# A change to a kernel

A Trainium2 kernel in raw Bass. Each change is traced through the code before it is run; then its result is given, and at the end why.

## The inputs

From the reference program:

~~~python
kernel_name = 'mk_gnn_preln_d4_gnn_r16_04ef42'
~~~

The reference program's inputs, by name, type and shape:

~~~text
x: float32 [3125, 64]
src: int32 [100000]
dst: int32 [100000]
edge_attr_64: float32 [100000, 64]
L0_gnn_Wl: float32 [64, 64]
L0_gnn_Wr: float32 [64, 64]
L0_gnn_att: float32 [1, 4, 16]
L0_gnn_W1: float32 [64, 128]
L0_gnn_b1: float32 [64]
L0_gnn_W2: float32 [64, 64]
L0_gnn_b2: float32 [64]
L1_gnn_W1: float32 [192, 64]
L1_gnn_b1: float32 [64]
L1_gnn_W2: float32 [192, 64]
L1_gnn_b2: float32 [64]
L2_gnn_W: float32 [64, 128]
L2_gnn_b: float32 [64]
L3_gnn_W_att: float32 [64, 512]
L3_gnn_att_src: float32 [8, 64]
L3_gnn_att_dst: float32 [8, 64]
L3_gnn_bias_att: float32 [64]
L3_gnn_W1: float32 [64, 128]
L3_gnn_b1: float32 [128]
L3_gnn_W2: float32 [128, 64]
L3_gnn_b2: float32 [64]
L3_gnn_ln1_g: float32 [64]
L3_gnn_ln1_b: float32 [64]
L3_gnn_ln2_g: float32 [64]
L3_gnn_ln2_b: float32 [64]
~~~

## The kernel

This version passes the check below. Parts that the changes do not touch are left out, as marked.

~~~python
import concourse.bass as bass
from concourse import mybir
from contextlib import ExitStack
import numpy as np
N, D, E = 3125, 64, 100000
P = 128
NC = -(-N // P)
NF = N // P
NR = N - NF * P
NP = NC * P
EP = 125
EC = E // EP
GT = 8
NG = E // (GT * P) + NC
NT = NG * GT
assert NG % 4 == 2 and NG <= P
NG0 = 2 * NG
SG = EC // (2 * GT)
HT = GT // 2
SR = NG // 4
ST = EC // (4 * HT) - SR
MID = (NG - 10) // 4
assert MID >= ST + 2 and (SR + ST) * 4 * HT == EC
REC = D + 2
EPS, SLOPE = 1e-5, 0.2
PM, DENC = 256, 448
VA = 5
BIG = 1e30
H0, H3 = 4, 8
LG = 11
SW = 1 << LG
KEYOFF = 13 << 20
KEYINF = (NC << 20) + P
BT = 16
NB = 93
MT = NB * BT
CJ = NC + 3
NFIL = NC * CJ
KP = 80
assert E // P + NC * NC + 3 * NC <= MT
def build(nc, t, out):
    F, I, U, BF = mybir.dt.float32, mybir.dt.int32, mybir.dt.uint32, mybir.dt.bfloat16
    ALU, ACT, AX = mybir.AluOpType, mybir.ActivationFunctionType, mybir.AxisListType.X
    ctx = ExitStack()
    with ctx:
        def sb(name, shape, dt=F):
            return ctx.enter_context(nc.sbuf_tensor(name, shape, dt))
        def ps(name, shape):
            return ctx.enter_context(nc.psum_tensor(name, shape, F))
        def sem(name):
            return ctx.enter_context(nc.semaphore(name))
        rec = nc.dram_tensor("rec_dram", (P * NT, REC), F).ap()
        recv = rec.rearrange("(p t) f -> p t f", p=P)
        slist = nc.dram_tensor("slist_dram", (P * NT, 2), F).ap()
        slv = slist.rearrange("(p t) f -> p t f", p=P)
        tab = [nc.dram_tensor(f"tab{k}_dram", (NP, w), F).ap() for k, w in ((0, D), (1, D + H3))]
        mt = nc.dram_tensor("mt_dram", (NB, P, BT * P), BF).ap()
# ... lines 58 to 70 left out
        jtab = sb("jtab", [1, MT], I)
# ... lines 72 to 75 left out
        arena = sb("arena", [P, 13312])
        arena2 = sb("arena2", [P, 6628])
        def cols(k, dt=F):
            v = arena[0:EP, k * EC:(k + 1) * EC]
            return v if dt == F else v.bitcast(dt)
# ... lines 81 to 84 left out
        slot = [cols(8), cols(9)]
# ... lines 86 to 94 left out
        at = [H3 * D]
        def under_V3(parts, *shape):
            size = int(np.prod(shape))
            at[0] += size
            names = "abc"[:len(shape)]
            return V3f[0:parts, at[0] - size:at[0]].rearrange(f"p ({' '.join(names)}) -> p {' '.join(names)}", **dict(zip(names, shape)))
# ... lines 101 to 113 left out
        G = sb("G", [P, 4, GT, D + H3])
# ... lines 115 to 133 left out
        V0 = sb("V0", [P, 2, GT, H0, D // H0 + 1])
        junk = sb("junk", [P, 2, GT * P], BF)
        ohf_ = oh[:].rearrange("p r t n -> p (r t n)")
        SB_ = [G[:].rearrange("p r t f -> p (r t f)")[:, 0:SW], ohf_[:, 0:SW]]
        bkoh = ohf_.bitcast(BF)[0:EP, :].rearrange("p (q f) -> p q f", q=2)[:, :, 0:2 * KP * NC].rearrange("p q (l c b) -> p q l c b", l=2, b=NC)
        KI = ohf_[:, 0:MT].bitcast(I)
        KI2 = ohf_[:, SW:SW + MT].bitcast(I)
        SL = G[:].rearrange("p r t f -> p (r t f)").bitcast(BF)[:, 0:MT]
        DL = G[:].rearrange("p r t f -> p (r t f)").bitcast(BF)[:, MT:2 * MT]
        mst = ohf_.bitcast(BF)[:, 2 * SW:4 * SW].rearrange("p (q f) -> p q f", q=2)
        Dg = junk[0:NC].rearrange("p q f -> p (q f)").bitcast(F)[:, 0:NFIL]
        kfm_i = arena2[:, 2200:2200 + NFIL].bitcast(I)
        itab = arena2[0:1, 2112:2112 + MT // 4].bitcast(I)
        kfm = arena2[:, 2200:2200 + NFIL]
        mring = ohf_.bitcast(BF).rearrange("p (r t n) -> p r t n", r=4, n=P)
        hsp = V3f.bitcast(BF)[:, 0:NC * 3 * D]
        hspv = hsp.rearrange("p (c k d) -> p c k d", k=3, d=D)
        X = sb("X", [P, NC, D])
        Hn = sb("Hn", [P, NC, D])
        M = sb("M", [P, NC * H3])
        AS = sb("AS", [P, NC, 2 * H3])
        Dn = arena2[:, 0:NC * H3]
        rden, rden0 = (arena2[:, k * NC * H3:(k + 1) * NC * H3].rearrange("p (c h) -> p c h", h=H3) for k in (2, 3))
        b1c0 = sb("b1c0", [D, 1]); b1c3 = sb("b1c3", [2 * D, 1])
        st = sb("st", [P, 4, NC])
        invdeg = sb("invdeg", [P, NC])
        hasin = sb("hasin", [P, NC])
        nbr_r = sb("nbr_r", [P, NC, D])
        deg = sb("deg", [P, NC])
        def area(k, n=1):
            return arena[:, k * NC * D:(k + n) * NC * D]
        GL = area(0).rearrange("p (c d) -> p c d", d=D)
        GR = area(3).rearrange("p (c d) -> p c d", d=D)
        NRT = area(1, 2)[0:D, :]
        CAT = area(4, 2).rearrange("p (c d) -> p c d", d=2 * D)
        T = area(6, 2)
        XC = arena2[:, 3328:3328 + NC * D].rearrange("p (c d) -> p c d", d=D)
        SQ = arena2[:, 3328 + NC * D:3328 + 2 * NC * D].rearrange("p (c d) -> p c d", d=D)
        A0 = arena2[:, 3328 + NC * D:3328 + NC * D + NC * H0 * (D // H0 + 1)]
        T2 = area(4, 2)
        own = {H0: area(4, 2).bitcast(BF)[:, 0:NC * 3 * D], H3: arena2[:, 4 * NC * H3:4 * NC * H3 + NC * 3 * H3 // 2].bitcast(BF)}
        TT = [ohT[:, q].rearrange("p t n -> p (t n)").bitcast(F) for q in range(2)]
        TB3 = arena[:, 0:NC * (D + H3)].rearrange("p (c d) -> p c d", d=D + H3)
        OUTN = XC
        acc3 = arena[:, 0:NC * H3 * D]
        wraw = sb("wraw", [D, 7 * D])
        WT = sb("WT", [P, 5, D])
# ... lines 181 to 189 left out
        acc = ps("acc", [P, 4 * 512])
        accw = ps("accw", [P, 512])
        pu = ps("pu", [P, 512])
        pt = ps("pt", [P, 1024])
        ptb = pt[:, 0:512].bitcast(BF)
        psT = pt[:, 512:1024].bitcast(BF)
        names = """iota sel rcp jdone const keys v cnt tot tcol end gm ct ctab rows blank fill attr0 attr1 recst pd scat0 scat1 sst
            sscat0 sscat1 sscat2 sscat3 rob rld0 rld1 rld2 rld3 roh rmm vl slist x wts wtp wtc lnv lns tsrc tp tc lin ev tb up upc xp
            aoh aohf atr aoht apen aown au asp ast asc abc amx amn amp acr apm ad aw av aag aA
            doh dohf dtr doht dpen down du dsp dst dsc dbc dmx dmn dmp dcr dpm dd dw dv dva dag dA
            dden ddn coh cmm init3
            fac ftp ftc fmm out
            bk bkm pdg pbc srt stp moh mmm mev mo0 mo1 ml0 ml1 ml2 ml3 pix""".split()
        names += [f"{x}{k}{r}" for x in "ad" for k in "jg" for r in range(4)]
        S = {x: sem("s_" + x) for x in names}
        attr_v = t["edge_attr_64"].rearrange("(p j) d -> p j d", p=EP)
        block = ctx.enter_context(nc.Block())
        def ring_slot(a, r):
            slot = (a.r + r * NB) % 4
            return slot, (len(range(slot, r * NB, 4)) + a.turn + 1) * 16
        def pairs(eng, n, body):
            for q in range(2):
                body(0, q, True)
            with eng.Fori(1, n) as i:
                for q in range(2):
                    body(i, q, False)
        class Group:
            def __init__(self, i, t):
                self.g, self.r, self.q, self.turn = i * 4 + t, t % 4, t % 2, i + t // 4
        def after(eng, which, val):
            if not (isinstance(val, int) and val <= 0):
                eng.wait_ge(which, val)
        def quads(eng, n, body, begin=0, end=None):
            if begin == 0:
                for t in range(4):
                    body(Group(0, t))
            turns = n // 4 if end is None else end
            if turns > max(begin, 1):
                with eng.Fori(max(begin, 1), turns) as i:
                    for t in range(4):
                        body(Group(i, t))
            if end is None:
                for t in range(n % 4):
                    body(Group(n // 4, t))
        def pipe(eng, n, step, part=1, between=None, extra=None):
            def at(i, t, all_in=False):
                step(*[Group(i, t + d) if all_in or 0 <= 4 * i + t + d < n else None for d in (2, 1, 0, -1)])
            turns = (n - 2) // 4
# ... lines 238 to 255 left out
        def _(sp):
# ... lines 257 to 287 left out
            def matrices_out(a):
                sp.wait_ge(S["mev"], 2 * a.g + 2)
                sp.dma_start(mt[bass.ds(a.g, 1)].rearrange("o p f -> p (o f)"), mst[:, a.q, :]).then_inc(S[f"mo{a.q}"], 16)
            quads(sp, NB, matrices_out)
            for q in range(2):
                sp.wait_ge(S[f"scat{q}"], SG * 16 * GT)
            def recs(a):
                after(sp, S["rmm"], a.g - 3)
                sp.dma_start(G[:, a.r, :, 0:REC], recv[:, bass.ds(a.g * GT, GT), :]).then_inc(S[f"rld{a.r}"], 16)
            quads(sp, NG, recs)
            def table(k, n, src):
                sp.wait_ge(S["tsrc"], n)
                sp.dma_start(tab[k].rearrange("(c p) d -> p c d", p=P), src).then_inc(S["tb"], 16)
            def stage_gathers(x, n, R0, mid=None):
                def body(a):
                    after(sp, S[f"{x}g{a.r}"], (R0[a.r] + a.turn) * 16 * GT)
                    sp.dma_start(jst[:, a.r, :], jidx[:, bass.ds(a.g * GT, GT)]).then_inc(S[f"{x}j{a.r}"], 16)
                if mid is None:
                    quads(sp, n, body)
                    return
                quads(sp, n, body, 0, mid)
                for r in range(4):
                    sp.wait_ge(S[f"sscat{r}"], (SR + ST) * 16 * HT)
                sp.dma_start(slraw[:], slv).then_inc(S["slist"], 16)
                quads(sp, n, body, mid, mid + 2)
                sp.wait_ge(S["jdone"], 2)
                quads(sp, n, body, mid + 2)
            table(0, 1, GR)
            sp.wait_ge(S["jdone"], 1)
            stage_gathers("a", NG0, (0,) * 4, MID)
            sp.wait_ge(S["aag"], NG0)
            for r in range(3):
                def matrices_in(a):
                    slot, _ = ring_slot(a, r)
                    after(sp, S["cmm"], r * NB + a.g - 3)
                    sp.dma_start(mring[:, slot].rearrange("p t n -> p (t n)"), mt[bass.ds(a.g, 1)].rearrange("o p f -> p (o f)")
                                 ).then_inc(S[f"ml{slot}"], 16)
                quads(sp, NB, matrices_in)
            table(1, 5, TB3)
            stage_gathers("d", NG, (0,) * 4)
            sp.wait_ge(S["xp"], 1)
            sp.dma_start(out[0:NF * P, :].rearrange("(c p) d -> p c d", p=P), OUTN[:, 0:NF, :]).then_inc(S["out"], 16)
            sp.dma_start(out[NF * P:N, :], OUTN[0:NR, NF, :]).then_inc(S["out"], 16)
            sp.wait_ge(S["out"], 32)
        @block.gpsimd
        def _(gp):
            gp.iota(iota_i[:], [[1, P]], base=0, channel_multiplier=0).then_inc(S["iota"], 1)
            gp.iota(pidx_i[:, 7:8], [[0, 1]], base=0, channel_multiplier=1).then_inc(S["pix"], 1)
            gp.iota(kfm_i, [[32, NC], [1, CJ]], base=0, channel_multiplier=0).then_inc(S["pix"], 1)
            gp.memset(ones[:], 1.0).then_inc(S["const"], 1)
            gp.memset(zrow[:], 0.0).then_inc(S["const"], 1)
# ... lines 339 to 358 left out
            gp.wait_ge(S["fill"], 16 * 3)
            def hold(sem_, val, count):
                gp.wait_ge(S["pd"], count)
                gp.wait_ge(sem_, val)
                nc.gpsimd.tensor_tensor(pdum[:, 1:2], pdum[:, 0:1], pdum[:, 0:1], ALU.add).then_inc(S["pd"], 1)
            def scatter_recs(i, q, first):
                hold(S[f"attr{q}"], (i + 1) * 16, i * 4 + 2 * q + 1)
                hold(S["recst"], (2 * i + q + 1) * 3, i * 4 + 2 * q + 2)
                for k in range(GT):
                    gp.indirect_dma_start(rec[:, :], bass.IndirectOffsetOnAxis(ap=rowst[:, q, k:k + 1], axis=0),
                                          recst[:, q, k, :], None).then_inc(S[f"scat{q}"], 16)
            pairs(gp, SG, scatter_recs)
            def scatter_s(g, r, count):
                hold(S["sst"], (g + 1) * 3, count)
                for k in range(HT):
                    gp.indirect_dma_start(slist[:, :], bass.IndirectOffsetOnAxis(ap=rowst[:, r, k:k + 1], axis=0),
                                          sst[:, r, k, :], None).then_inc(S[f"sscat{r}"], 16)
            quads(gp, 4 * SR, lambda a: scatter_s(a.g, a.r, SG * 4 + 1 + a.g))
            held = [SG * 4 + 4 * SR + 1]
            def gather(x, n, R0, k, wd, freed, scatters=0):
                gp.wait_ge(S["tb"], 16 * (k + 1))
                def rows(a, base, per):
                    at = base + a.g * per
                    hold(S[f"{x}j{a.r}"], (R0[a.r] + a.turn + 1) * 16, at)
                    which, val = freed(a)
                    if isinstance(val, int) and val <= 0:
                        which, val = S[f"{x}j{a.r}"], 16
                    hold(which, val, at + 1)
                    for j in range(GT):
                        gp.indirect_dma_start(G[:, a.r, j, 0:wd], None, tab[k][:, :],
                                              bass.IndirectOffsetOnAxis(ap=jst[:, a.r, j:j + 1], axis=0)).then_inc(S[f"{x}g{a.r}"], 16)
                def rows_and_scatter(a):
                    rows(a, held[0], 3)
                    scatter_s(a.g + 4 * SR, a.r, held[0] + a.g * 3 + 2)
                if scatters:
                    quads(gp, n, rows_and_scatter, 0, scatters)
                    held[0] += 4 * scatters
                quads(gp, n, lambda a: rows(a, held[0], 2), scatters)
                held[0] += 2 * n
            gather("a", NG0, (0,) * 4, 0, D, lambda a: (S["av"], a.g - 3), ST)
            gather("d", NG, (0,) * 4, 1, D + H3, lambda a: (S["dag"], a.g - 3))
        @block.scalar
        def _(act):
            A = nc.scalar
            act.wait_ge(S["wtp"], 1)
            A.copy(WT[0:D, :, :], pt[0:D, 0:5 * D].rearrange("p (k d) -> p k d", d=D)).then_inc(S["wtc"], 1)
            for k in (2, 4):
                A.copy(WT[D:2 * D, k, :], pt[D:2 * D, k * D:(k + 1) * D]).then_inc(S["wtc"], 1)
            ntc, nln = [0], [0]
            def transposed(K, dst=None):
                for b in range(-(-NC // 4)):
                    m = min(4, NC - 4 * b) * P
                    act.wait_ge(S["tp"], ntc[0] + 1)
                    bank = (ntc[0] % 2) * 512
                    A.copy((T if dst is None else dst)[0:K, b * 512:b * 512 + m], pt[0:K, bank:bank + m]).then_inc(S["tc"], 1)
                    ntc[0] += 1
            def sqrt_():
                nln[0] += 1
                act.wait_ge(S["lnv"], nln[0])
                A.activation(st[:, 2, :], st[:, 1, :], ACT.Sqrt).then_inc(S["lns"], 1)
            def ff_up(n0, func, K, b1):
                for g in range(8):
                    act.wait_ge(S["up"], n0 + g + 1)
                    A.activation(T2[0:K, g * 400:(g + 1) * 400], (pu, accw)[g % 2][0:K, 0:400], func, bias=b1[:]).then_inc(S["upc"], 1)
            sqrt_()
            transposed(D)
            act.wait_ge(S["rows"], 2)
            def stage(i, q, first):
                c = bass.ds((i * 2 + q) * GT, GT)
                if not first:
                    act.wait_ge(S[f"scat{q}"], i * 16 * GT)
                nc.scalar.dma_start(recst[:, q, :, 0:D], attr_v[:, c, :]).then_inc(S[f"attr{q}"], 16)
                nc.scalar.copy(recst[:, q, :, D:D + 1], idf[1][:, c].unsqueeze(2)).then_inc(S["recst"], 1)
                nc.scalar.copy(recst[:, q, :, D + 1:D + 2], lof[0][:, c].unsqueeze(2)).then_inc(S["recst"], 1)
                nc.scalar.copy(rowst[:, q, :], rowidx[0][:, c]).then_inc(S["recst"], 1)
# ... lines 434 to 436 left out
            def stage_s(s, r, turn):
                c = bass.ds(s * HT, HT)
                after(act, S[f"sscat{r}"], turn * 16 * HT)
                nc.scalar.copy(sst[:, r, :, 0:1], idf[0][:, c].unsqueeze(2)).then_inc(S["sst"], 1)
                nc.scalar.copy(sst[:, r, :, 1:2], lof[1][:, c].unsqueeze(2)).then_inc(S["sst"], 1)
                nc.scalar.copy(rowst[:, r, 0:HT], rowidx[1][:, c]).then_inc(S["sst"], 1)
            def rec_oh(a):
                act.wait_ge(S["roh"], a.g + 1)
                after(act, S["rmm"], a.g - 1)
                nc.scalar.copy(ohb[:, a.q], oh[:, a.r]).then_inc(S["rob"], 1)
            def rec_oh_and_stage(a):
                rec_oh(a)
                stage_s(a.g, a.r, a.turn)
# ... lines 450 to 454 left out
                def rescale(b):
                    act.wait_ge(S[x + "mn"], 3 * b.g + 2)
                    after(act, S[x + "A"], 2 * (b.g - 1))
                    A.activation(cr[:, b.q, 0:H], cr[:, b.q, 0:H], ACT.Exp).then_inc(S[x + "cr"], 1)
                def step(z, a, b, c):
                    def weighted(k):
                        for h in range(H):
                            last = A.activation(V3[:, k, h, :], G[:, c.r, k, 0:D], ACT.Copy,
                                                scale=w[:, c.q, k * H + h:k * H + h + 1])
                        last.then_inc(S[x + "va"], 1)
# ... lines 465 to 521 left out
        def _(v):
            V = nc.vector
            n = [0]
            def link(ins):
                n[0] += 1
                ins.then_inc(S["v"], 1)
                v.wait_ge(S["v"], n[0])
# ... lines 529 to 544 left out
            with v.Fori(0, NC) as b:
                bs = iota[0:EP, bass.ds(b, 1)]
                for l in range(2):
                    V.tensor_scalar(mask[l], bkf[l], bs, 0.0, ALU.is_equal, ALU.add,
                                    accum_out=cnt[l][:, bass.ds(b, 1)]).then_inc(S["cnt"], 1)
                v.wait_ge(S["cnt"], b * 2 + 2)
            v.wait_ge(S["tot"], 1)
# ... lines 552 to 564 left out
            v.wait_ge(S["ct"], 1)
            V.tensor_scalar(ctab[:, :], acc[0:1, 0:2 * NG], float(NC - 1), None, ALU.min).then_inc(S["ctab"], 1)
            with v.Fori(0, NC) as b:
                bs = iota[0:EP, bass.ds(b, 1)]
# ... lines 569 to 571 left out
                for l in range(2):
                    V.tensor_tensor_scan(pos[l], sone, mask[l], off[l][:, bass.ds(b, 1)], ALU.mult, ALU.add).then_inc(S["vl"], 1)
                v.wait_ge(S["vl"], b * 7 + 4)
                V.memset(vdum[:, 0:1], 0.0).then_inc(S["vl"], 1)
                for l in range(2):
                    V.copy_predicated(slot[l], mask[l].bitcast(U), pos[l]).then_inc(S["vl"], 1)
                v.wait_ge(S["vl"], b * 7 + 7)
            for l in range(2):
# ... lines 580 to 584 left out
                link(V.scalar_tensor_tensor(slot[l], pos[0], float(NT), pos[1], ALU.mult, ALU.add))
                V.tensor_copy(rowidx[l][:], slot[l]).then_inc(S["rows"], 1)
            def bucket_ones(i, q, first):
                c = bass.ds((i * 2 + q) * KP, KP)
                if not first:
                    v.wait_ge(S["bkm"], i * 2 + q - 1)
                for l in range(2):
                    V.tensor_tensor(bkoh[:, q, l], iota[0:EP, 0:NC].unsqueeze(1).to_broadcast([EP, KP, NC]),
                                    bkf[l][:, c].unsqueeze(2).to_broadcast([EP, KP, NC]), ALU.is_equal).then_inc(S["bk"], 1)
            pairs(v, EC // (2 * KP), bucket_ones)
            link(V.memset(SB_[0], float(KEYINF - KEYOFF)))
# ... lines 596 to 599 left out
            link(V.tensor_tensor(keys, keys, lof[1], ALU.add))
            v.wait_ge(S["pix"], 2)
            link(V.tensor_copy(kcol[:], pidx_i[:, 7:8]))
            for q in range(7):
# ... lines 604 to 606 left out
            link(V.tensor_scalar(kfm, kfm_i, float(1 << 15), float(-(NC << 20)), ALU.mult, ALU.add))
            v.wait_ge(S["bkm"], EC // KP)
            count = pu[0:NC, 160:160 + NC]
            tiles, ti, need = pads[:, 0:NC], pads[:, 32:32 + NC], pads[:, 64:64 + CJ]
# ... lines 611 to 627 left out
            def norm(dst, src, g=None, b=None):
                link(V.tensor_reduce(st[:, 0, :], src, AX, ALU.add))
                link(V.tensor_scalar(st[:, 0, :], st[:, 0, :], 1.0 / D, None, ALU.mult))
                link(V.tensor_tensor(XC, src, st[:, 0, :].unsqueeze(2).to_broadcast([P, NC, D]), ALU.subtract))
                link(V.tensor_tensor(SQ, XC, XC, ALU.mult))
                link(V.tensor_reduce(st[:, 1, :], SQ, AX, ALU.add))
                V.tensor_scalar(st[:, 1, :], st[:, 1, :], 1.0 / D, EPS, ALU.mult, ALU.add).then_inc(S["lnv"], 1)
                nln[0] += 1
                v.wait_ge(S["lns"], nln[0])
                link(V.reciprocal(st[:, 3, :], st[:, 2, :]))
                link(V.tensor_tensor(XC, XC, st[:, 3, :].unsqueeze(2).to_broadcast([P, NC, D]), ALU.mult))
                if g is None:
                    link(V.tensor_scalar(dst, XC, 0.0, None, ALU.max))
                else:
                    link(V.tensor_tensor(XC, XC, lnb[:, g, :].unsqueeze(1).to_broadcast([P, NC, D]), ALU.mult))
                    link(V.tensor_tensor(dst, XC, lnb[:, b, :].unsqueeze(1).to_broadcast([P, NC, D]), ALU.add))
# ... lines 644 to 649 left out
            def parts_of(rows, H, width):
                p = [own[H].rearrange("p (c k d) -> p c k d", k=3, d=width)[:, :, k, :] for k in range(3)]
                left = SQ[:, :, 0:width]
                link(V.tensor_copy(p[0], rows))
                link(V.tensor_tensor(left, rows, p[0], ALU.subtract))
                link(V.tensor_copy(p[1], left))
                link(V.tensor_tensor(p[2], left, p[1], ALU.subtract))
# ... lines 657 to 674 left out
                def halves(buf, lo, step):
                    if size is None:
                        return buf.rearrange("p (g k d) -> p g k d", k=2, d=dist)[:, :, lo, :]
                    both = buf.rearrange("p (o r g k d) -> p o r g k d", r=2, g=size // (2 * dist), k=2, d=dist)
                    return [both[:, :, r, :, lo if r == 0 or not step else 1 - lo, :] for r in range(2)]
# ... lines 680 to 691 left out
            def signed(k):
                buf = SB_[at[0]]
                link(V.tensor_scalar(buf, buf, sgn[:, k - LG:k - LG + 1], None, ALU.mult))
# ... lines 695 to 720 left out
            V.memset(vdum[:, 0:1], 0.0).then_inc(S["srt"], 1)
            v.wait_ge(S["stp"], 4 * turned[0] + 4)
            link(V.tensor_copy(KI.rearrange("p (g b) -> p b g", b=BT), acc[:, :].rearrange("p (b g) -> p b g", g=P)[:, :, 0:NB]))
            link(V.tensor_scalar(KI2, KI, 255, None, ALU.bitwise_and))
# ... lines 725 to 732 left out
            def matrix_ones(u, q):
                after(v, S["mmm"], u - 1)
                for o, lo in ((ohT, SL), (ohb, DL)):
                    V.tensor_tensor(o[:, q], iotab[:].unsqueeze(1).to_broadcast([P, GT, P]),
                                    lo[:, bass.ds(u * GT, GT)].unsqueeze(2).to_broadcast([P, GT, P]), ALU.is_equal).then_inc(S["moh"], 1)
            def matrix_kept(u, q, slot, uses):
                v.wait_ge(S["mmm"], u + 1)
                after(v, S[f"mo{slot}"], uses * 16)
                V.tensor_copy(mst[:, slot, q * GT * P:(q + 1) * GT * P], acc[:, q * GT * P:(q + 1) * GT * P]).then_inc(S["mev"], 1)
            def matrices(a):
                matrix_ones(a.g * 2, 0)
                if not (isinstance(a.g, int) and a.g == 0):
                    matrix_kept(a.g * 2 - 1, 1, 1 - a.q, (a.turn - a.r // 4) * 2 + a.r // 2 - 1 if a.q else a.turn * 2 + a.r // 2 - 1)
                matrix_ones(a.g * 2 + 1, 1)
                matrix_kept(a.g * 2, 0, a.q, a.turn * 2 + a.r // 2)
            quads(v, NB, matrices)
            matrix_kept(2 * NB - 1, 1, (NB - 1) % 2, (NB - 1) // 2)
            for q in range(2):
                v.wait_ge(S[f"mo{q}"], 16 * len(range(q, NB, 2)))
            def rec_tiles(a):
                v.wait_ge(S[f"rld{a.r}"], (a.turn + 1) * 16)
                c = bass.ds(a.g * GT, GT)
                V.tensor_copy(jidx[:, c].unsqueeze(2), G[:, a.r, :, D:D + 1]).then_inc(S["rcp"], 1)
                V.tensor_copy(iloc[:, c].unsqueeze(2), G[:, a.r, :, D + 1:REC]).then_inc(S["rcp"], 1)
                after(v, S["rmm"], a.g - 3)
                V.tensor_tensor(oh[:, a.r], iota1.unsqueeze(1).to_broadcast([P, GT, P]),
                                G[:, a.r, :, D + 1:REC].to_broadcast([P, GT, P]), ALU.is_equal).then_inc(S["roh"], 1)
# ... lines 760 to 766 left out
            deg_b = invdeg[:].unsqueeze(2).to_broadcast([P, NC, D])
            V.tensor_tensor(nbr_r[:], nbr_r[:], deg_b, ALU.mult).then_inc(S["ev"], 1)
            V.memset(vdum[:, 0:1], 0.0).then_inc(S["jdone"], 1)
            def second_list():
                v.wait_ge(S["slist"], 16)
                link(V.tensor_copy(iloc[:, NT:2 * NT], slraw[:, :, 1]))
                link(V.tensor_copy(jidx[:, NT:2 * NT], slraw[:, :, 0]))
                V.memset(vdum[:, 3:4], 0.0).then_inc(S["jdone"], 1)
            def chunk_of(g):
                return nc.values_load(ctab[0:1, bass.ds(g, 1)], engines=[mybir.EngineType.DVE], min_val=0, max_val=NC - 1,
                                      skip_runtime_bounds_check_because="the table is capped at the last chunk")
            def onehots(o, which, a):
                V.tensor_tensor(o, iotab[:].unsqueeze(1).to_broadcast([P, GT, P]),
                                iloc[:, bass.ds(a.g * GT, GT)].unsqueeze(2).to_broadcast([P, GT, P]),
                                ALU.is_equal).then_inc(which, 1)
            def attention(x, n, H):
                HD = D // H0 + 1 if H == H0 else D
# ... lines 784 to 804 left out
                def step(z, a, b, c):
                    def maxima(heads):
                        for h in heads:
                            v.wait_ge(S[x + "bc"], H * b.g + h + 1)
                            after(v, S[x + "mx"], H * b.g + h - 1)
                            V.memset(vdum[:, 1 + h % 2:2 + h % 2], 0.0)
                            V.tensor_tensor_reduce(out=junk[:, h % 2], in0=pen[:, b.q].rearrange("p t n -> p (t n)"),
                                                   in1=acc[:, (h % 2) * 1024:(h % 2) * 1024 + 1024], scale=1.0, scalar=-BIG,
                                                   op0=ALU.add, op1=ALU.max, accum_out=mx[:, b.q, h:h + 1]).then_inc(S[x + "mx"], 1)
                    def add_up():
                        cc = chunk_of(c.g)
                        v.wait_ge(S[x + "ag"], c.g + 1)
                        v.wait_ge(S[x + "cr"], c.g + 1)
                        at = 2 * c.g
                        after(v, S[x + "A"], at)
                        so = Asum[:, bass.ds(cc * (H * HD), H * HD)]
                        V.tensor_tensor(so.rearrange("p (h d) -> p h d", h=H), so.rearrange("p (h d) -> p h d", h=H),
                                        cr[:, c.q, 0:H].unsqueeze(2).to_broadcast([P, H, HD]), ALU.mult).then_inc(S[x + "A"], 1)
                        v.wait_ge(S[x + "A"], at + 1)
                        V.tensor_tensor(so, so, accw[:, 0:H * HD], ALU.add).then_inc(S[x + "A"], 1)
                    def add_weights():
                        dn = Dn[:, bass.ds(chunk_of(c.g) * H, H)]
                        v.wait_ge(S["dden"], c.g + 1)
                        v.wait_ge(S[x + "cr"], c.g + 1)
                        after(v, S["ddn"], 2 * c.g)
                        V.tensor_tensor(dn, dn, cr[:, c.q, 0:H], ALU.mult).then_inc(S["ddn"], 1)
                        v.wait_ge(S["ddn"], 2 * c.g + 1)
                        V.tensor_tensor(dn, dn, pu[:, DENC:DENC + H], ALU.add).then_inc(S["ddn"], 1)
# ... lines 833 to 858 left out
                    if a:
# ... lines 860 to 863 left out
                        if H == H0:
# ... lines 865 to 870 left out
                            after(v, S[x + "d"], 3 * (a.g - 1))
                            V.tensor_reduce(s_a, work[:].rearrange("p t (h d) -> p (t h) d", h=H0), AX, ALU.add).then_inc(S[x + "u"], 1)
                        else:
                            after(v, S[x + "d"], 3 * (a.g - 1))
# ... lines 875 to 884 left out
                        V.tensor_copy(p3[0], s3).then_inc(S[x + "sp"], 1)
                        v.wait_ge(S[x + "sp"], 4 * a.g + 1)
                        V.tensor_tensor(r3, s3, p3[0], ALU.subtract).then_inc(S[x + "sp"], 1)
                        V.tensor_tensor(p3[1], s3, p3[0], ALU.subtract).then_inc(S[x + "sp"], 1)
                        v.wait_ge(S[x + "sp"], 4 * a.g + 3)
                        V.tensor_tensor(p3[2], r3, p3[1], ALU.subtract).then_inc(S[x + "sp"], 1)
# ... lines 891 to 897 left out
                    if b:
# ... lines 899 to 902 left out
                        pm = (accw if H == H0 else pu)[:, PM:PM + 3 * wd].rearrange("p (t k h) -> p t h k", k=3, h=H)
                        V.tensor_reduce(mne[:, 0:wd].rearrange("p (t h) -> p t h", h=H), pm, AX, ALU.add).then_inc(S[x + "d"], 1)
                        v.wait_ge(S[x + "d"], 3 * b.g + 1)
                        V.tensor_tensor(w_b, sc[:, b.q, 0:wd], mne[:, 0:wd], ALU.subtract).then_inc(S[x + "d"], 1)
# ... lines 907 to 930 left out
            n[0] += 1
            V.tensor_copy(CAT[:, :, D:2 * D], Hn[:]).then_inc(S["ev"], 1)
            v.wait_ge(S["lin"], 3)
            link(V.tensor_tensor(X[:], X[:], acc_n, ALU.add))
            def split_rows():
                link(V.tensor_copy(hspv[:, :, 0, :], Hn[:]))
                link(V.tensor_tensor(SQ, Hn[:], hspv[:, :, 0, :], ALU.subtract))
                link(V.tensor_copy(hspv[:, :, 1, :], SQ))
                V.tensor_tensor(hspv[:, :, 2, :], SQ, hspv[:, :, 1, :], ALU.subtract).then_inc(S["tsrc"], 1)
            norm(Hn[:], X[:])
            split_rows()
            for r in range(3):
                v.wait_ge(S["cmm"], (r + 1) * NB)
                link(V.tensor_copy(CAT[:, :, 0:D], Hn[:]))
                link(V.tensor_tensor(CAT[:, :, D:2 * D], acc_n, deg_b, ALU.mult))
                if r == 2:
                    link(V.tensor_tensor(CAT[:, :, D:2 * D], CAT[:, :, D:2 * D], Hn[:], ALU.subtract))
                V.memset(vdum[:, 0:1], 0.0).then_inc(S["ev"], 1)
                v.wait_ge(S["lin"], 4 + r)
                if r == 0:
                    link(V.tensor_scalar(Hn[:], acc_n, 0.0, None, ALU.max))
                    split_rows()
                    continue
                if r == 1:
                    link(V.tensor_scalar(XC, acc_n, 0.0, None, ALU.max))
                else:
                    link(V.tensor_tensor(XC, acc_n, hasin[:].unsqueeze(2).to_broadcast([P, NC, D]), ALU.mult))
# ... lines 958 to 994 left out
        def _(pe):
# ... lines 996 to 1010 left out
            def bucket_count(i, q, first):
                pe.wait_ge(S["bk"], 4 * i + 2 * q + 2)
                for k in range(KP):
                    last = nc.tensor.matmul(pu[0:NC, 160:160 + NC], bkoh[:, q, 0, k, :], bkoh[:, q, 1, k, :],
                                            start=first and q == 0 and k == 0, stop=True, skip_group_check=True)
                last.then_inc(S["bkm"], 1)
            pairs(pe, EC // (2 * KP), bucket_count)
            pe.wait_ge(S["wts"], 16 * 31)
# ... lines 1019 to 1025 left out
            def transposes(src, K):
                for b in range(-(-NC // 4)):
                    if ntp[0] >= 2:
                        pe.wait_ge(S["tc"], ntp[0] - 1)
                    bank = (ntp[0] % 2) * 512
                    for j in range(min(4, NC - 4 * b)):
                        last = nc.tensor.transpose(pt[0:K, bank + j * P:bank + (j + 1) * P], src[:, 4 * b + j, :], ident[:])
                    last.then_inc(S["tp"], 1)
                    ntp[0] += 1
            def product(parts, width, bk=None):
                pe.wait_ge(S["tc"], ntp[0])
                for c in range(NC):
                    o = acc[:, c * width:(c + 1) * width]
                    for n, (TL, K, R) in enumerate(parts):
                        last = nc.tensor.matmul(o, TL[0:K, c * P:(c + 1) * P], R, start=n == 0, stop=n == len(parts) - 1 and bk is None)
                    if bk is not None:
                        last = nc.tensor.matmul(o, ones[0:1, :], bias[:, bk, :], start=False, stop=True)
                last.then_inc(S["lin"], 1)
            def hidden(W, K, n0):
                pe.wait_ge(S["tc"], ntp[0])
                for g in range(8):
                    if g >= 2:
                        pe.wait_ge(S["upc"], n0 + g - 1)
                    nc.tensor.matmul((pu, accw)[g % 2][0:W.shape[1], 0:400], W, T[0:K, g * 400:(g + 1) * 400],
                                     start=True, stop=True).then_inc(S["up"], 1)
                pe.wait_ge(S["upc"], n0 + 8)
            def zero_acc():
                for k in range(4):
                    nc.tensor.matmul(acc[:, k * 512:(k + 1) * 512], zrow[0:1, 0:P], zrow[0:1, :], start=True, stop=True,
                                     skip_group_check=True)
                zero_accw()
            def zero_accw():
                nc.tensor.matmul(accw[:, :], zrow[0:1, 0:P], zrow[0:1, :], start=True, stop=True, skip_group_check=True)
# ... lines 1059 to 1065 left out
            def chunk_of(g):
                return nc.values_load(ctab[0:1, bass.ds(g, 1)], engines=[mybir.EngineType.PE], min_val=0, max_val=NC - 1,
                                      skip_runtime_bounds_check_because="the table is capped at the last chunk")
            pe.wait_ge(S["pdg"], 1)
            for h in range(2):
                last = nc.tensor.matmul(pt[:, h * 512:h * 512 + NFIL // 2], ones[0:NC, :], Dg[:, h * NFIL // 2:(h + 1) * NFIL // 2],
                                        start=True, stop=True)
            last.then_inc(S["pbc"], 1)
            at = 0
            for k in range(15):
                pe.wait_ge(S["srt"], k + 1)
                if k % 2 == 0:
                    at = (at + (LG * (LG + 1) // 2 if k == 0 else 1 + LG)) % 2
                else:
                    at = (at + 1 + (k + 1) // 2) % 2
                for b in range(16):
                    last = nc.tensor.transpose(acc[:, b * P:(b + 1) * P], SB_[at][:, b * P:(b + 1) * P], ident[:])
                    if b % 4 == 3:
                        last.then_inc(S["stp"], 1)
            def matrix_mm(a):
                for q in range(2):
                    u = a.g * 2 + q
                    pe.wait_ge(S["moh"], u * 2 + 2)
                    after(pe, S["mev"], u - 1)
                    for k in range(GT):
                        last = nc.tensor.matmul(acc[:, (q * GT + k) * P:(q * GT + k + 1) * P], ohT[:, q, k, :], ohb[:, q, k, :],
                                                start=True, stop=True)
                    last.then_inc(S["mmm"], 1)
            quads(pe, NB, matrix_mm)
            pe.wait_ge(S["mev"], 2 * NB)
            zero_acc()
            def rec_mm(a):
                chunk = chunk_of(a.g)
                pe.wait_ge(S["rob"], a.g + 1)
                pe.wait_ge(S["roh"], a.g + 1)
                o, od = acc[:, bass.ds(chunk * D, D)], accw[:, bass.ds(chunk, 1)]
                for k in range(GT):
                    nc.tensor.matmul(o, oh[:, a.r, k, :], G[:, a.r, k, 0:D], start=False, stop=True, skip_group_check=True)
                    last = nc.tensor.matmul(od, ohb[:, a.q, k, :], onesb[:], start=False, stop=True, skip_group_check=True)
                last.then_inc(S["rmm"], 1)
            quads(pe, NG, rec_mm)
            def attention(x, n, H, width):
                sel = sel0 if H == H0 else sel3
                HD = D // H0 + 1 if H == H0 else D
                pmb = accw if H == H0 else pu
                def step(z, a, b, c):
                    def spread(h):
                        after(pe, S[x + "mx"], H * b.g + h - 1)
                        for j in range(2):
                            last = nc.tensor.matmul(acc[:, (h % 2) * 1024 + j * 512:(h % 2) * 1024 + j * 512 + 512], sel[:, h, :],
                                                    sT[0:3 * H, b.q, j * 512:(j + 1) * 512], start=True, stop=True)
                        last.then_inc(S[x + "bc"], 1)
                    def own_rows():
                        at = chunk_of(a.g) * (3 * width)
                        pe.wait_ge(S[x + "oht"], a.g + 1)
                        after(pe, S[x + "u"], (4 if H == H0 else 2) * (a.g - 1) + 1)
                        for k in range(GT):
                            for j in range(3):
                                last = nc.tensor.matmul(pu[:, k * width:(k + 1) * width], ohT[:, a.q, k, :],
                                                        own[H][:, bass.ds(at + j * width, width)], start=j == 0, stop=j == 2)
                        last.then_inc(S[x + "own"], 1)
                    def parts_transposed():
                        pe.wait_ge(S[x + "sp"], 4 * (a.g + 1))
                        after(pe, S[x + "sc"], a.g)
                        pa = part[:, a.q].rearrange("p t k h -> p (t k h)")
                        for k in range(GT):
                            last = nc.tensor.transpose(psT[0:3 * H, k * P:(k + 1) * P], pa[:, k * 3 * H:(k + 1) * 3 * H], identb[:])
                        last.then_inc(S[x + "st"], 1)
                    def gathered(k):
                        if H == H0:
                            left = V0[:, c.q, k].rearrange("p h e -> p (h e)")
                        else:
                            left = V3[:, k].rearrange("p h d -> p (h d)")
                            if k < GT - VA:
                                pe.wait_ge(S[x + "v"], (GT - VA) * c.g + k + 1)
                            else:
                                pe.wait_ge(S[x + "va"], VA * c.g + k - (GT - VA) + 1)
                        m = nc.tensor.matmul(accw[:, 0:H * HD], oh[:, c.r, k, :], left, start=k == 0, stop=k == GT - 1)
                        if k == GT - 1:
                            m.then_inc(S[x + "ag"], 1)
# ... lines 1146 to 1193 left out
                        parts_transposed()
                pipe(pe, n, step)
            pe.wait_ge(S["ev"], 3)
            pe.wait_ge(S["jdone"], 1)
            pe.wait_ge(S["sel"], 8)
            attention("a", NG0, H0, D)
            pe.wait_ge(S["ev"], 4)
            transposes(CAT, 2 * D)
            hidden(WT[:, 2, :], 2 * D, 0)
            product([(T2, D, WT[0:D, 3, :])], D, 0)
            for r in range(3):
                pe.wait_ge(S["tsrc"], 2 + r)
                zero_acc()
                def mean_mm(a):
                    slot, landed = ring_slot(a, r)
                    pe.wait_ge(S[f"ml{slot}"], landed)
                    for g in range(BT // 4):
                        chunk = nc.values_load(itab[0:1, bass.ds(a.g * (BT // 4) + g, 1)], engines=[mybir.EngineType.PE], min_val=0, max_val=NC - 1,
                                               skip_runtime_bounds_check_because="the table is capped at the last chunk")
                        o = acc[:, bass.ds(chunk * D, D)]
                        for k in range(4):
                            rows = nc.values_load(jtab[0:1, bass.ds(a.g * BT + g * 4 + k, 1)], engines=[mybir.EngineType.PE], min_val=0,
                                                  max_val=NC - 1, skip_runtime_bounds_check_because="the table is capped at the last chunk")
                            for m in range(3):
                                last = nc.tensor.matmul(o, mring[:, slot, g * 4 + k, :], hsp[:, bass.ds(rows * (3 * D) + m * D, D)],
                                                        start=False, stop=True, skip_group_check=True)
                    last.then_inc(S["cmm"], 1)
                quads(pe, NB, mean_mm)
                pe.wait_ge(S["ev"], 5 + r)
                transposes(CAT, 2 * D)
                if r == 0:
                    transposes(nbr_r[:], D)
                if r < 2:
                    product([(T, 2 * D, W1a[:, r, :]), (NRT, D, W1b[:, r, :])], D, 1 + r)
                else:
                    product([(T, 2 * D, WT[:, 4, :])], D, 3)
            pe.wait_ge(S["ev"], 8)
            transposes(Hn[:], D)
            product([(T, D, Asd[:].rearrange("p s h -> p (s h)"))], 2 * H3)
# ... lines 1233 to 1254 left out
_INS = ['x', 'src', 'dst', 'edge_attr_64', 'L0_gnn_Wl', 'L0_gnn_Wr', 'L0_gnn_att', 'L0_gnn_W1', 'L0_gnn_b1', 'L0_gnn_W2', 'L0_gnn_b2',
# ... lines 1256 to 1258 left out
def kernel(**inputs):
# ... lines 1260 to 1265 left out
    for name in _INS:
        a = _np.ascontiguousarray(inputs[name])
        arrays[f"in_{name}_dram"] = a
        args[name] = nc.dram_tensor(f"in_{name}_dram", a.shape, _mybir.dt.from_np(a.dtype), kind="ExternalInput").ap()
    out = nc.dram_tensor("out_0_dram", (N, D), _mybir.dt.float32, kind="ExternalOutput").ap()
# ... lines 1271 to 1274 left out
~~~

## The check

Each version is built for the chip and then run in the instruction-level simulator with its race detector on. The run must end, and the outputs must be finite and agree with the reference within bounds. A version can fail by a data race, a semaphore race, a deadlock, NaN or inf, wrong values, a read of memory that it has not written, or a refusal by the build. The simulator fills memory that was never written with NaN and refuses most reads of bytes that still belong to an earlier tile.

## Change 1, to the kernel above

~~~diff
--- before.py
+++ after.py
@@ -143,7 +143,7 @@
         mst = ohf_.bitcast(BF)[:, 2 * SW:4 * SW].rearrange("p (q f) -> p q f", q=2)
         Dg = junk[0:NC].rearrange("p q f -> p (q f)").bitcast(F)[:, 0:NFIL]
         kfm_i = arena2[:, 2200:2200 + NFIL].bitcast(I)
-        itab = arena2[0:1, 2112:2112 + MT // 4].bitcast(I)
+        itab = arena[0:1, 12800:12800 + MT // 4].bitcast(I)
         kfm = arena2[:, 2200:2200 + NFIL]
         mring = ohf_.bitcast(BF).rearrange("p (r t n) -> p r t n", r=4, n=P)
         hsp = V3f.bitcast(BF)[:, 0:NC * 3 * D]
@@ -164,7 +164,8 @@
             return arena[:, k * NC * D:(k + n) * NC * D]
         GL = area(0).rearrange("p (c d) -> p c d", d=D)
         GR = area(3).rearrange("p (c d) -> p c d", d=D)
-        NRT = area(1, 2)[0:D, :]
+        NRT = arena2[0:D, 0:2 * NC * D]
+        SUM3 = area(0, 3)
         CAT = area(4, 2).rearrange("p (c d) -> p c d", d=2 * D)
         T = area(6, 2)
         XC = arena2[:, 3328:3328 + NC * D].rearrange("p (c d) -> p c d", d=D)
@@ -199,7 +200,7 @@
             doh dohf dtr doht dpen down du dsp dst dsc dbc dmx dmn dmp dcr dpm dd dw dv dva dag dA
             dden ddn coh cmm init3
             fac ftp ftc fmm out
-            bk bkm pdg pbc srt stp moh mmm mev mo0 mo1 ml0 ml1 ml2 ml3 pix""".split()
+            cadd bk bkm pdg pbc srt stp moh mmm mev mo0 mo1 ml0 ml1 ml2 ml3 pix""".split()
         names += [f"{x}{k}{r}" for x in "ad" for k in "jg" for r in range(4)]
         S = {x: sem("s_" + x) for x in names}
         attr_v = t["edge_attr_64"].rearrange("(p j) d -> p j d", p=EP)
@@ -219,6 +220,8 @@
         def after(eng, which, val):
             if not (isinstance(val, int) and val <= 0):
                 eng.wait_ge(which, val)
+        def group_sum(g):
+            return acc[:, g * 512:g * 512 + 3 * D]
         def quads(eng, n, body, begin=0, end=None):
             if begin == 0:
                 for t in range(4):
@@ -319,7 +322,7 @@
             for r in range(3):
                 def matrices_in(a):
                     slot, _ = ring_slot(a, r)
-                    after(sp, S["cmm"], r * NB + a.g - 3)
+                    after(sp, S["cmm"], (r * NB + a.g - 3) * (BT // 4))
                     sp.dma_start(mring[:, slot].rearrange("p t n -> p (t n)"), mt[bass.ds(a.g, 1)].rearrange("o p f -> p (o f)")
                                  ).then_inc(S[f"ml{slot}"], 16)
                 quads(sp, NB, matrices_in)
@@ -379,22 +382,20 @@
                 gp.wait_ge(S["tb"], 16 * (k + 1))
                 def rows(a, base, per):
                     at = base + a.g * per
+                    which, val = freed(a)
+                    after(gp, which, val)
                     hold(S[f"{x}j{a.r}"], (R0[a.r] + a.turn + 1) * 16, at)
-                    which, val = freed(a)
-                    if isinstance(val, int) and val <= 0:
-                        which, val = S[f"{x}j{a.r}"], 16
-                    hold(which, val, at + 1)
                     for j in range(GT):
                         gp.indirect_dma_start(G[:, a.r, j, 0:wd], None, tab[k][:, :],
                                               bass.IndirectOffsetOnAxis(ap=jst[:, a.r, j:j + 1], axis=0)).then_inc(S[f"{x}g{a.r}"], 16)
                 def rows_and_scatter(a):
-                    rows(a, held[0], 3)
-                    scatter_s(a.g + 4 * SR, a.r, held[0] + a.g * 3 + 2)
+                    rows(a, held[0], 2)
+                    scatter_s(a.g + 4 * SR, a.r, held[0] + a.g * 2 + 1)
                 if scatters:
                     quads(gp, n, rows_and_scatter, 0, scatters)
                     held[0] += 4 * scatters
-                quads(gp, n, lambda a: rows(a, held[0], 2), scatters)
-                held[0] += 2 * n
+                quads(gp, n, lambda a: rows(a, held[0], 1), scatters)
+                held[0] += n
             gather("a", NG0, (0,) * 4, 0, D, lambda a: (S["av"], a.g - 3), ST)
             gather("d", NG, (0,) * 4, 1, D + H3, lambda a: (S["dag"], a.g - 3))
         @block.scalar
@@ -940,9 +941,22 @@
             norm(Hn[:], X[:])
             split_rows()
             for r in range(3):
-                v.wait_ge(S["cmm"], (r + 1) * NB)
+                link(V.memset(SUM3, 0.0))
+                def add_group(a):
+                    chunks = nc.values_load_multi_w_load_instructions(
+                        itab[0:1, bass.ds(a.g * (BT // 4), BT // 4)], engines=[mybir.EngineType.DVE], min_val=0, max_val=NC - 1,
+                        skip_runtime_bounds_check_because="the table is capped at the last chunk")[1]
+                    for g in range(BT // 4):
+                        done = (r * NB + a.g) * (BT // 4) + g
+                        o = SUM3[:, bass.ds(chunks[g] * (3 * D), 3 * D)]
+                        v.wait_ge(S["cmm"], done + 1)
+                        after(v, S["cadd"], done)
+                        V.tensor_tensor(o, o, group_sum(g), ALU.add).then_inc(S["cadd"], 1)
+                quads(v, NB, add_group)
+                v.wait_ge(S["cadd"], (r + 1) * NB * (BT // 4))
                 link(V.tensor_copy(CAT[:, :, 0:D], Hn[:]))
-                link(V.tensor_tensor(CAT[:, :, D:2 * D], acc_n, deg_b, ALU.mult))
+                link(V.tensor_reduce(XC, SUM3.rearrange("p (c k d) -> p c d k", k=3, d=D), AX, ALU.add))
+                link(V.tensor_tensor(CAT[:, :, D:2 * D], XC, deg_b, ALU.mult))
                 if r == 2:
                     link(V.tensor_tensor(CAT[:, :, D:2 * D], CAT[:, :, D:2 * D], Hn[:], ALU.subtract))
                 V.memset(vdum[:, 0:1], 0.0).then_inc(S["ev"], 1)
@@ -1203,21 +1217,19 @@
             product([(T2, D, WT[0:D, 3, :])], D, 0)
             for r in range(3):
                 pe.wait_ge(S["tsrc"], 2 + r)
-                zero_acc()
                 def mean_mm(a):
                     slot, landed = ring_slot(a, r)
                     pe.wait_ge(S[f"ml{slot}"], landed)
                     for g in range(BT // 4):
-                        chunk = nc.values_load(itab[0:1, bass.ds(a.g * (BT // 4) + g, 1)], engines=[mybir.EngineType.PE], min_val=0, max_val=NC - 1,
-                                               skip_runtime_bounds_check_because="the table is capped at the last chunk")
-                        o = acc[:, bass.ds(chunk * D, D)]
+                        done = (r * NB + a.g) * (BT // 4) + g
+                        rows = nc.values_load_multi_w_load_instructions(
+                            jtab[0:1, bass.ds(a.g * BT + g * 4, 4)], engines=[mybir.EngineType.PE], min_val=0, max_val=NC - 1,
+                            skip_runtime_bounds_check_because="the table is capped at the last chunk")[1]
+                        after(pe, S["cadd"], done - 3)
                         for k in range(4):
-                            rows = nc.values_load(jtab[0:1, bass.ds(a.g * BT + g * 4 + k, 1)], engines=[mybir.EngineType.PE], min_val=0,
-                                                  max_val=NC - 1, skip_runtime_bounds_check_because="the table is capped at the last chunk")
-                            for m in range(3):
-                                last = nc.tensor.matmul(o, mring[:, slot, g * 4 + k, :], hsp[:, bass.ds(rows * (3 * D) + m * D, D)],
-                                                        start=False, stop=True, skip_group_check=True)
-                    last.then_inc(S["cmm"], 1)
+                            last = nc.tensor.matmul(group_sum(g), mring[:, slot, g * 4 + k, :], hsp[:, bass.ds(rows[k] * (3 * D), 3 * D)],
+                                                    start=k == 0, stop=k == 3, skip_group_check=True)
+                        last.then_inc(S["cmm"], 1)
                 quads(pe, NB, mean_mm)
                 pe.wait_ge(S["ev"], 5 + r)
                 transposes(CAT, 2 * D)
~~~

### Trace

1. The hunks in order.
- `itab` moves from `arena2` to `arena[0:1, 12800:13172]` (MT = 1488, MT//4 = 372).
- `NRT` moves to `arena2[0:D, 0:3200]`. `SUM3 = area(0, 3)` is new: arena columns 0..4799.
- New semaphore `cadd`.
- `group_sum(g)` is acc columns g·512 .. g·512+191, the g-th bank of `acc`.
- SP `matrices_in`: the `cmm` wait is multiplied by 4.
- Pool `gather`: the `freed` hold becomes a bare wait; the `pd` counts shrink.
- Vector: memset of `SUM3`, `add_group`, a reduce into `XC`.
- PE `mean_mm`: `zero_acc()` goes; four matmuls of 192 columns per group; `cmm` rises per group; a wait on `cadd`.

2. `itab`. `T = area(6, 2)` ends at 8·1600 = 12800, as do `acc3` (25·8·64) and `cols(15)`. 12800 + 372 = 13172 ≤ 13312, so the range is inside `arena` and clear of every printed view. The line that writes `itab` is left out; it lies in the vector block near the sort, under the same name, before `add_group` on the same engine, with `link` waits in between. The reader changes from PE to DVE, which only shortens the dependency.

3. `NRT`. The new range 0..3199 of `arena2` covers the old `itab` (moved away), `kfm` (2200..2899, used before the sort), `Dn` (0..199), `rden`, `rden0` (400..799) and `own[H3]` (800..1099). `XC` starts at 3328, clear. ScalarE writes `NRT` after the transposes of `nbr_r` at r = 0, behind `ev` ≥ 5; PE reads it in `product` for r = 0 and 1. `Dn`, `rden` and `own[H3]` have H3 shapes and belong to the "d" attention, after r = 2. The uses of `rden0` are left out. NP = 3200 columns fit exactly.

4. `SUM3` covers `GL` (area 0) and areas 1, 2, the old `NRT`. Could the memset hit a live reader? It follows `v.wait_ge(S["lin"], 3)`, so the attention "a" and the first feed-forward are finished. `GR` (area 3), `CAT`, `T2` (area 4, 5) and `T` are outside. `TB3` (0..1799) is written later, after the linked reduce of r = 2. The memset is linked, so every byte is written before the first add. At r = 1 the memset follows the linked reduce of r = 0.

5. PE against DVE on the four banks. `done` runs 0..371 for r = 0, up to 1115 at r = 2, a.g = 92, g = 3.
- PE: `after(pe, S["cadd"], done - 3)`. Bank g was last read by add number done−4, which raises `cadd` to done−3. For done = 0..3 the wait is skipped; done = 4 waits for 1; done = 200 waits for 197, the add of done 196, bank 0.
- DVE: `v.wait_ge(S["cmm"], done + 1)`, raised by the last matmul of group done. The Trainium skill, TensorE: Matmul & The Clock Gate, states that matmuls complete in program order, so the increment covers all four.
- While DVE reads bank g, PE can be at most three groups ahead, in other banks.
- Neither waits in a cycle: PE done needs add done−4, add done needs PE done.
- `after(v, S["cadd"], done)` orders each add after the previous one, which covers repeated chunks of `SUM3`.

6. Accumulation flags. `start=k == 0` opens one group per bank, and only one group is open in a bank at a time. The Trainium skill, PSUM — Partial Sum Buffer, states that the first flag clears the bits of the bank and overwrites, so `zero_acc()` is unnecessary there. 192 fp32 columns fit a bank. The add has one PSUM input and one SBUF input, which VectorE allows.

7. Other users of `acc` around the loop. Before r = 0, DVE reads `acc_n` in the linked `X` add, then `split_rows` raises `tsrc` to 2, which PE waits for. After the loop, `product` writes `acc` behind `ev` ≥ 5 + r, raised after `v.wait_ge(S["cadd"], (r + 1) * 372)`. At r = 1, PE starts behind `tsrc` ≥ 3, after the linked read of `acc_n`. At r = 2, `tsrc` ≥ 4 comes from lines left out; the same wait guarded `zero_acc()` on the same banks. `zero_acc()` carried no wait. It also zeroed `accw`; printed later writers of `accw` (`hidden`, `gathered`) use `start=True` at the first matmul.

8. Values. Before: the sum over k and m of mring·hsp part m, per chunk. Now each group gives three partial sums side by side, layout (k d), added at chunk·192 and reduced over k through `"p (c k d) -> p c d k"`. The maximum offset is 24·192 + 192 = 4800. `XC` is scratch: written by the reduce, read at once by the multiply, both linked. At r = 1 and 2 it is rewritten later from `acc_n`; whether a value in `XC` had to survive from r = 1 is in lines left out, and `norm` overwrites it anyway.

9. SP ring. The load for batch n = r·93 + a.g reuses the slot of batch n−4, whose last group raises `cmm` to 4(n−3). The wait is `(n - 3) * 4`: n = 4 waits for 4, n = 278 for 1100. Exact.

10. Pool `pd` counts. NG = 97 + 25 = 122, NG0 = 244, SG = 50, SR = 30, ST = 20. `held` starts at 321, which equals the `pd` value after 200 + 120 holds and the initial one. Scatter phase, 80 groups: group g waits 321 + 2g, then 322 + 2g; the last leaves 481. `held` becomes 401; group 80 waits 481, group 243 waits 644 and leaves 645; `held` becomes 645, and "d" starts there. No count is out of reach.

11. Does the slot-free wait still guard the gathers into `G`? The order is now: wait `av` ≥ g−3, wait `pd`, wait on the index load, the dummy `tensor_tensor`, then the indirect DMAs. The Trainium skill, DMA: Bandwidth & Descriptors, states that semaphore waits happen on the issuing sequencer before dispatch, so the `freed` wait precedes the DMAs. There are now three waits ahead of one dummy op in place of two; all three stand before it in program order. Could the swap deadlock? Both conditions were required before the DMAs already; the index load of group g depends only on gathers of g−4, issued earlier. For g ≤ 2 in the first turn the wait is dropped, as the old code substituted a redundant one.

12. Registers. Four values are loaded at once per group on PE and per batch on DVE, within `Fori` bodies of four batches; indices reach jtab 1487 and itab 371, inside both tables. PE loads as many rows as before and no chunk. The Trainium skill does not say how many registers an engine has.

13. Weighing. Every count closes exactly, and no certain fault appears. The riskiest new access is the PE rewrite of bank g against the DVE read, closed by `after(pe, S["cadd"], done - 3)`. Lesser risks are the `NRT` overlay on `rden0`, the bare Pool wait and the builder's handling of the multi-load. The forecast is a pass.

Verdict before the run: it passes the check (chance of passing: 66 in 100).

### Result

The version passed the check. It also gave the right result on a Trainium2 chip.

## Why change 1 passed

A near version failed with a data race:

~~~text
PsumBankConflict: PSUM bank conflict (core 0): DVE READ(acc) and the earlier PE WRITE(acc) both use PSUM bank 0, partitions 0-31, and nothing orders them: the earlier instruction is PE instruction #20282 and engine DVE is only synchronized with PE instructions through #20278.
Prior Instruction I-12784 :  PE Matmult out=[dt.float32@acc_set+192:[[2048, 128], [1, 192]]] in=[dt.bfloat16@V3_set:R[PE_tmp_12782][[8192, 128], [1, 192]], dt.bfloat16@oh_set+896:[[8192, 128], [1, 128]]] start_tensor_calc=False stop_tensor_calc=True tile_size=(128, 128) tile_position=(0, 0)  update:S[s_cmm]++1
[cut]
~~~

From that version to this one:

~~~diff
--- before.py
+++ after.py
@@ -221,7 +221,6 @@
             if not (isinstance(val, int) and val <= 0):
                 eng.wait_ge(which, val)
-        def group_sum(a, g):
-            at = (a.q * 2 + g // 2) * 512 + (g % 2) * 3 * D
-            return acc[:, at:at + 3 * D]
+        def group_sum(g):
+            return acc[:, g * 512:g * 512 + 3 * D]
         def quads(eng, n, body, begin=0, end=None):
             if begin == 0:
@@ -953,5 +952,5 @@
                         v.wait_ge(S["cmm"], done + 1)
                         after(v, S["cadd"], done)
-                        V.tensor_tensor(o, o, group_sum(a, g), ALU.add).then_inc(S["cadd"], 1)
+                        V.tensor_tensor(o, o, group_sum(g), ALU.add).then_inc(S["cadd"], 1)
                 quads(v, NB, add_group)
                 v.wait_ge(S["cadd"], (r + 1) * NB * (BT // 4))
@@ -1227,7 +1226,7 @@
                             jtab[0:1, bass.ds(a.g * BT + g * 4, 4)], engines=[mybir.EngineType.PE], min_val=0, max_val=NC - 1,
                             skip_runtime_bounds_check_because="the table is capped at the last chunk")[1]
-                        after(pe, S["cadd"], done - 7)
+                        after(pe, S["cadd"], done - 3)
                         for k in range(4):
-                            last = nc.tensor.matmul(group_sum(a, g), mring[:, slot, g * 4 + k, :], hsp[:, bass.ds(rows[k] * (3 * D), 3 * D)],
+                            last = nc.tensor.matmul(group_sum(g), mring[:, slot, g * 4 + k, :], hsp[:, bass.ds(rows[k] * (3 * D), 3 * D)],
                                                     start=k == 0, stop=k == 3, skip_group_check=True)
                         last.then_inc(S["cmm"], 1)
~~~

The tightest spot is the hand-over of `acc` between PE's `mean_mm` and DVE's `add_group`. The Trainium skill, PSUM — Partial Sum Buffer, states that two engines on one bank and quadrant collide even at different columns, so the guard here must go by bank. `group_sum(g)` returns `acc[:, g * 512:g * 512 + 3 * D]`: one bank per group. `v.wait_ge(S["cmm"], done + 1)` puts the read after the group's last matmul, and `after(pe, S["cadd"], done - 3)` keeps PE out of bank g until the add of group done−4 has finished.

The near version packed two groups into a bank: `(a.q * 2 + g // 2) * 512 + (g % 2) * 3 * D` puts group 0 at column 0 and group 1 at column 192 of bank 0. Its `done - 7` covers only reuse of the same columns eight groups later, so PE writes group 1 while DVE reads group 0. The message fits: the prior matmul writes `acc_set+192`, 192 columns, and raises `s_cmm`, the last matmul of group g = 1; DVE is synchronized only through #20278, not #20282. The DVE read is the add of group g = 0 of that batch: the add of g = 1 waits on `cmm` for that very matmul. No chip run of the near version is shown; by the skill page the two engines collide there whenever these unordered accesses overlap in time.

The trace in hindsight. The forecast was right. Step 5 decided it: one bank per group and `after(pe, S["cadd"], done - 3)`; "at most three groups ahead, in other banks" is the property the near version lacked. Step 11 is false in two details. The `freed` wait is dropped for g ≤ 3, not g ≤ 2, since `a.g - 3` is 0 at g = 3 and `after` skips it. The index load does not depend only on the gathers of g−4: `stage_gathers` also stands behind `jdone` and, from `MID` on, behind the `sscat` waits. Its conclusion holds, because both conditions were already required before the DMAs. The other numbered steps hold against the printed code. Several rested on left-out lines: step 2 assumed where `itab` is written and that links follow; step 3 the uses of `rden0`; step 4 when `TB3` is written; step 7 `tsrc` ≥ 4; step 8 whether `XC` must survive; step 10 inferred the initial `pd` increment. The pass and the right chip result settle these for this input, along with the register use, the multi-load and the bare Pool wait.

To carry over. To carry over: when PE and VectorE pipeline through slices of one PSUM tensor, map each slice to its bank and quadrant and check that the waits separate the engines per bank and quadrant, not per column range; a second slice in the same bank and quadrant needs the reader's wait to cover it too, or the writer to wait for the reader before it writes that slice.
